# A change to a kernel

A Trainium2 kernel in raw Bass. Each change is traced through the code before it is run; then its result is given, and at the end why.

## The inputs

From the reference program:

~~~python
kernel_name = 'mk_macaron_d1_jaxref_r8_d97eaf'
_drawn_inputs = setup_inputs
def setup_inputs(seed: int=0):
    np.random.seed(seed)
    _w = jnp.asarray
    def _L0_attn_setup():
        import jax, jax.numpy as jnp
        import numpy as np
        HIDDEN = 128
        TILE = 128
        key = jax.random.key(seed)
        ks = jax.random.split(key, 9)
        B, S, D = (2, 512, HIDDEN)
        s = 1.0 / np.sqrt(D)
        return {'batch': jax.random.normal(ks[0], (B, S, D), jnp.float32), 'Wq': jax.random.normal(ks[1], (D, D), jnp.float32) * s, 'bq': jax.random.normal(ks[2], (D,), jnp.float32) * 0.01, 'Wk': jax.random.normal(ks[3], (D, D), jnp.float32) * s, 'bk': jax.random.normal(ks[4], (D,), jnp.float32) * 0.01, 'Wv': jax.random.normal(ks[5], (D, D), jnp.float32) * s, 'bv': jax.random.normal(ks[6], (D,), jnp.float32) * 0.01, 'Wo': jax.random.normal(ks[7], (D, D), jnp.float32) * s, 'bo': jax.random.normal(ks[8], (D,), jnp.float32) * 0.01}
    _L0_attn_in = _L0_attn_setup()
    def _L0_ffn_setup():
        import jax, jax.numpy as jnp
        import numpy as np
        TOP_K = 2
        E = 8
        D = 128
        F = 256
        B, S = (2, 128)
        key = jax.random.key(seed)
        ks = jax.random.split(key, 8)
        sc = 0.02
        return {'x_bsD': jax.random.normal(ks[0], (B, S, D), dtype=jnp.float32), 'router_DE': jax.random.normal(ks[1], (D, E), dtype=jnp.float32) * sc, 'w_in_shared_FD': jax.random.normal(ks[2], (F, D), dtype=jnp.float32) * sc, 'w_out_shared_DF': jax.random.normal(ks[3], (D, F), dtype=jnp.float32) * sc, 'w_swiglu_FD': jax.random.normal(ks[4], (F, D), dtype=jnp.float32) * sc, 'w_in_eDF': jax.random.normal(ks[5], (E, D, F), dtype=jnp.float32) * sc, 'w_swiglu_eDF': jax.random.normal(ks[6], (E, D, F), dtype=jnp.float32) * sc, 'w_out_eFD': jax.random.normal(ks[7], (E, F, D), dtype=jnp.float32) * sc}
    _L0_ffn_in = _L0_ffn_setup()
    _d = {'L0_attn_batch': _L0_attn_in['batch'], 'L0_attn_Wq': _L0_attn_in['Wq'], 'L0_attn_bq': _L0_attn_in['bq'], 'L0_attn_Wk': _L0_attn_in['Wk'], 'L0_attn_bk': _L0_attn_in['bk'], 'L0_attn_Wv': _L0_attn_in['Wv'], 'L0_attn_bv': _L0_attn_in['bv'], 'L0_attn_Wo': _L0_attn_in['Wo'], 'L0_attn_bo': _L0_attn_in['bo'], 'L0_ffn_router_DE': _L0_ffn_in['router_DE'], 'L0_ffn_w_in_shared_FD': _L0_ffn_in['w_in_shared_FD'], 'L0_ffn_w_out_shared_DF': _L0_ffn_in['w_out_shared_DF'], 'L0_ffn_w_swiglu_FD': _L0_ffn_in['w_swiglu_FD'], 'L0_ffn_w_in_eDF': _L0_ffn_in['w_in_eDF'], 'L0_ffn_w_swiglu_eDF': _L0_ffn_in['w_swiglu_eDF'], 'L0_ffn_w_out_eFD': _L0_ffn_in['w_out_eFD']}
    _x0 = _d['L0_attn_batch']
    _d['L0_attn_batch'] = jax.random.normal(jax.random.fold_in(jax.random.key(seed), 1), (16, 512, 128), dtype=_x0.dtype)
    del _x0
    return _d
def setup_inputs(seed=0):
    import zlib
    import numpy as np
    out = dict(_drawn_inputs(seed))
    spreads = {}
    factors = {'L0_attn_bq': 8.0,
     'L0_attn_bk': 8.0,
     'L0_attn_bv': 5.242,
     'L0_attn_bo': 5.433,
     'L0_ffn_router_DE': 8.0,
     'L0_ffn_w_in_shared_FD': 6.836,
     'L0_ffn_w_out_shared_DF': 6.76,
     'L0_ffn_w_swiglu_FD': 6.826,
     'L0_ffn_w_in_eDF': 8.0,
     'L0_ffn_w_swiglu_eDF': 8.0,
     'L0_ffn_w_out_eFD': 8.0}
    for name, (base, spread) in spreads.items():
        noise = np.random.default_rng([zlib.crc32(name.encode()), seed]).standard_normal(out[name].shape)
        drawn = base * np.exp(spread * noise) if base else spread * noise
        out[name] = jnp.asarray(drawn.astype(out[name].dtype))
    for name, factor in factors.items():
        out[name] = (out[name] * factor).astype(out[name].dtype)
    return out
~~~

## The kernel

This version passes the check below. Parts that the changes do not touch are left out, as marked.

~~~python
from contextlib import ExitStack
import concourse.bass as bass
from concourse import mybir
F32 = mybir.dt.float32
F32R = mybir.dt.float32r
BF16 = mybir.dt.bfloat16
I32 = mybir.dt.int32
U32 = mybir.dt.uint32
ACT = mybir.ActivationFunctionType
ALU = mybir.AluOpType
AXX = mybir.AxisListType.X
P = 128
BT = 4
TOPK = 2
EPS = 1e-5
ds = bass.ds
# ... lines 17 to 27 left out
def macaron(nc, batch, wq, bq, wk, bk, wv, bv, wo, bo, router, w_in_sh, w_out_sh, w_sw_sh,
            w_in_e, w_sw_e, w_out_e, out):
    B, S, D = batch.shape
# ... lines 31 to 33 left out
    NB = T // BT
# ... lines 35 to 38 left out
    CAP = N + 2 * P
    SLOTS = 8
    XB = 8
    NT = TOPK * T // 2 + E - 1
    NW = -(-NT // SLOTS)
    NTAB = NW * SLOTS
    DUMMY = 8
    assert NTAB - TOPK * T // 2 <= DUMMY
    AT_DEST, AT_GATE = D, D + 1
    ROW = D + 2
    PADS = TOPK * N
    SCALE = float(D) ** -0.5
    SENT = BT * TOPK * 16
    RB = 4
    AB = 3
    YBUFS = 4
    EARLY = 2
    GROUPS = [(0, 1), (1, 4), (4, 8), (8, 12), (12, 16)]
    LAST_OF = {hi - 1: g for g, (lo, hi) in enumerate(GROUPS)}
    FIRST_OF = {lo: g for g, (lo, hi) in enumerate(GROUPS)}
    x_t = batch.rearrange("b (j p) d -> p (b j) d", p=P)
    out_t = out.rearrange("b (j p) d -> p (b j) d", p=P)
    pairs = nc.dram_tensor("pairs", [E * CAP + DUMMY * 2 * P, ROW], F32).ap()
    results = nc.dram_tensor("results", [PADS + (E + DUMMY) * 2 * P, D], F32).ap()
    results_t = results[0:PADS, :].rearrange("(k t p) d -> p k t d", k=TOPK, p=P)
    with ExitStack() as ctx:
        def sb(name, shape, dt=F32, mem=ctx):
            return mem.enter_context(nc.sbuf_tensor(name, shape, dt))
        def sem(name):
            return ctx.enter_context(nc.semaphore(name))
        def sems(name, n):
            return [sem(f"{name}{i}") for i in range(n)]
        bank = [ctx.enter_context(nc.psum_tensor(f"bank{i}", [P, 512], F32)) for i in range(8)]
        X = sb("X", [P, T, D])
        XTR = sb("XTR", [P, N])
        WE = sb("WE", [P, E * 4 * F], F32R)
        WOE = sb("WOE", [P, E * FC * D])
        SHH = sb("SHH", [P, 2 * F], F32R)
        SHL = sb("SHL", [P, 2 * F], F32R)
        WOS = sb("WOS", [P, FC, D])
        WT = sb("WT", [P, 3, D])
        RT = sb("RT", [P, E])
        bq_s = sb("bq_s", [P, 1])
        bk_s = sb("bk_s", [P, 1])
        bias2 = sb("bias2", [2, 2, D], F32R)
        one2 = sb("one2", [2, P], F32R)
        ident = sb("ident", [P, P])
        before = sb("before", [P, P], BF16)
        ones = sb("ones", [P, P], BF16)
        expert_no = sb("expert_no", [P, E])
        region = sb("region", [P, E])
        next_row = sb("next_row", [P, E])
        dest = sb("dest", [P, TOPK, T], I32)
        pad_rows = sb("pad_rows", [P, 2 * E, ROW])
        pad_at = sb("pad_at", [1, E], I32)
        eps_c = sb("eps_c", [P, 1])
        ints = sb("ints", [P, E * 2], I32)
        tile_no = sb("tile_no", [1, NTAB])
        places = sb("places", [1, SLOTS])
        upto = sb("upto", [1, E, E])
        tile_i = sb("tile_i", [1, NTAB], I32)
        expert_of = sb("expert_of", [1, NTAB])
        row_of = sb("row_of", [1, NTAB], I32)
        words_f = sb("words_f", [1, NW])
        words_of = sb("words_of", [1, NW], I32)
        tcnt = sb("tcnt", [1, 4, E])
        tcnt_i = sb("tcnt_i", [1, 2, E], I32)
        tee = sb("tee", [1, E, E])
        tot_t = sb("tot_t", [1, 3, NTAB])
        tbl_s = sb("tbl", [1, NTAB, E])
        SC = sb("SC", [P, BT, E])
        TOP = sb("TOP", [P, 2, BT, 8])
        TOPI = sb("TOPI", [P, BT, 8], U32)
        TNH = sb("TNH", [P, 2, BT, TOPK])
        HOT = sb("HOT", [P, BT, TOPK, E])
        HOTB = sb("HOTB", [P, BT, E], BF16)
        RANK = sb("RANK", [P, BT, E])
        PICK = sb("PICK", [P, BT, TOPK, E])
        POS = sb("POS", [P, RB, BT, TOPK], U32)
        vec = sem("vector_steps")
        act_s = sem("scalar_steps")
        pool_s = sem("pool_steps")
        k = dict((n, sem(n)) for n in (
            "router_loaded weights_loaded small_loaded bias_loaded prep_turned prep_split prep_folded prep_done consts "
            "table_done pads_known pads_written padded "
            "std1 stats1 normed xt_turned xt_copied xt_split scored topped gate_raw gated picked ranked "
            "rank_taken pay1 pay2 placed up0 up1 silu0 silu1 hid0 hid1 down shared_added xt_high weights_high "
            "xs_scaled xs_turned xs_high xs_low e_weights e_up0 e_up1 e_silu e_hid e_down e_out "
            "summed a_added a_stats a_log a_rstd a_shift a_normed a_turned a_copied q_made k_made v_made "
            "q_ready k_ready v_ready weighed updated r_stats r_log r_rstd kept_split combined").split())
        x_loaded = sems("x_loaded", len(GROUPS))
        y_loaded = sems("y_loaded", 2)
        yf_loaded = sems("yf_loaded", YBUFS)
        scattered1 = sems("scattered1_", RB)
        scattered2 = sems("scattered2_", AB)
        xs_loaded = sems("xs_loaded", XB)
        y_sent = sems("y_sent", XB)
        stored = sems("stored", 2)
        s_made = sems("s_made", BT)
        m_ready = sems("m_ready", BT)
        probs_ready = sems("probs_ready", BT)
        scaled = sems("scaled", 2)
        p_turned = sems("p_turned", BT)
        p_copied = sems("p_copied", BT)
        av_made = sems("av_made", BT)
        def x_block(b):
            return X[:, BT * b:BT * b + BT, :]
        def x_tile(b, j):
            return X[:, BT * b + j:BT * b + j + 1, :]
        def chunk(ap, j):
            return ap[:, j * P:(j + 1) * P]
        vec_at = [0]
        def pe_rank(pe, n, to):
            pe.wait_ge(k["picked"], n + 1)
            if n:
                pe.wait_ge(k["rank_taken"], n)
            rk = to[:, 64:64 + BT * E]
            hot = HOTB[:, :, :].rearrange("p j e -> p (j e)")
            pe.matmul(rk, before[:, :], hot, start=True, stop=False)
            for s in range(1, BT):
                pe.matmul(rk[:, s * E:], ones[:, :], hot[:, 0:(BT - s) * E], start=False, stop=(s == BT - 1))
            tot = to[:, 64 + BT * E:64 + (BT + 1) * E]
            for j in range(BT):
                mm = pe.matmul(tot, ones[:, :], hot[:, j * E:(j + 1) * E], start=(j == 0), stop=(j == BT - 1))
            mm.then_inc(k["ranked"], 1)
        def pe_turn(pe, n, pay, to):
            pe.wait_ge(k["normed"], n + 1)
            for j in range(BT):
                mm = pe.transpose(chunk(to, j), pay[:, 0, j, 0:D], ident[:, :])
            mm.then_inc(k["xt_turned"], 1)
        def pe_score(pe, n, xt):
            pe.wait_ge(k["xt_copied"], n + 1)
            if n:
                pe.wait_ge(k["topped"], n)
            for j in range(BT):
                mm = pe.matmul(bank[1][:, j * E:(j + 1) * E], chunk(xt, j), RT[:, :], start=True, stop=True)
            mm.then_inc(k["scored"], 1)
        def dve_top(dve, st, n):
            dve.wait_ge(k["scored"], n + 1)
            st.did(dve.tensor_copy(SC[:, :, :].rearrange("p j e -> p (j e)"), bank[1][:, 0:BT * E]))
            st.settle()
            for j in range(BT):
                ins = dve.max(TOP[:, n % 2, j, :], SC[:, j, :])
            ins.then_inc(k["topped"], 1)
        def dve_pick(dve, st, n):
            dve.wait_ge(k["topped"], n + 1)
            for j in range(BT):
                ins = dve.max_index(TOPI[:, j, :], TOP[:, n % 2, j, :], SC[:, j, :])
            st.did(ins)
            st.settle()
            st.did(dve.tensor_tensor(HOT[:, :, :, :],
                                     TOPI[:, :, 0:TOPK].unsqueeze(3).to_broadcast([P, BT, TOPK, E]),
                                     expert_no[:, :].unsqueeze(1).unsqueeze(1).to_broadcast([P, BT, TOPK, E]),
                                     ALU.is_equal))
            st.settle()
            dve.tensor_tensor(HOTB[:, :, :], HOT[:, :, 0, :], HOT[:, :, 1, :], ALU.add).then_inc(k["picked"], 1)
        def dve_place(dve, st, n, buf, ranks):
            dve.wait_ge(k["ranked"], n + 1)
            st.did(dve.tensor_tensor(RANK[:, :, :], ranks[:, 64:64 + BT * E].rearrange("p (j e) -> p j e", e=E),
                                     next_row[:, :].unsqueeze(1).to_broadcast([P, BT, E]), ALU.add))
            st.settle()
            dve.tensor_tensor(next_row[:, :], ranks[:, 64 + BT * E:64 + (BT + 1) * E], next_row[:, :], ALU.add)\
                .then_inc(k["rank_taken"], 1)
            st.did(dve.tensor_tensor(PICK[:, :, :, :], HOT[:, :, :, :],
                                     RANK[:, :, :].unsqueeze(2).to_broadcast([P, BT, TOPK, E]), ALU.mult))
            st.settle()
            with nc.allow_low_precision(reason="row numbers: whole, below 2^24"):
                dve.tensor_reduce(POS[:, buf, :, :], PICK[:, :, :, :], AXX, ALU.add).then_inc(k["placed"], 1)
        def pool_scatter(pool, n, buf, pay, sent):
            pool.wait_ge(k["pay1"], n + 1)
            pool.wait_ge(k["gated"], n + 1)
            pool.wait_ge(k["placed"], n + 1)
            for j in range(BT):
                for c in range(TOPK):
                    pool.indirect_dma_start(pairs, bass.IndirectOffsetOnAxis(ap=POS[:, buf, j, c:c + 1], axis=0),
                                            pay[:, c, j, :], None).then_inc(sent, 16)
        def dve_table_ends(dve, st, ffn):
# ... lines 216 to 224 left out
            st.did(dve.tensor_copy(tiles, tcnt_i[:, 1, :]))
            st.settle()
            st.did(dve.tensor_tensor(tee[:, :, :], upto[:, :, :], tiles.unsqueeze(1).to_broadcast([1, E, E]), ALU.mult))
            st.settle()
            st.did(dve.tensor_reduce(ends, tee[:, :, :], AXX, ALU.add))
            st.settle()
        def dve_table_experts(dve, st):
            ends, ex = tcnt[:, 2, :], tot_t[:, 0, :]
            st.did(dve.tensor_tensor(tbl_s[:, :, :], tile_no[:, :].unsqueeze(2).to_broadcast([1, NTAB, E]),
                                     ends.unsqueeze(1).to_broadcast([1, NTAB, E]), ALU.is_ge))
            st.settle()
            st.did(dve.tensor_reduce(ex, tbl_s[:, :, :], AXX, ALU.add))
            st.settle()
        def dve_table_rows(dve, st):
            tbl, tiles = tbl_s[:, :, :], tcnt[:, 1, :]
            ex, gone, row = tot_t[:, 0, :], tot_t[:, 1, :], tot_t[:, 2, :]
            st.did(dve.tensor_tensor(tbl, tbl, tiles.unsqueeze(1).to_broadcast([1, NTAB, E]), ALU.mult))
            st.did(dve.tensor_scalar(expert_of[:, :], ex, float(E - 1), None, ALU.min))
            st.settle()
            st.did(dve.tensor_reduce(gone, tbl, AXX, ALU.add))
            st.did(dve.tensor_tensor(expert_of[:, :].rearrange("a (r u) -> a r u", u=SLOTS),
                                     expert_of[:, :].rearrange("a (r u) -> a r u", u=SLOTS),
                                     places[:, :].unsqueeze(1).to_broadcast([1, NW, SLOTS]), ALU.mult))
            st.settle()
            st.did(dve.tensor_tensor(row, tile_no[:, :], gone, ALU.subtract))
            st.did(dve.tensor_scalar(ex, ex, float(CAP), None, ALU.mult))
            st.did(dve.tensor_reduce(words_f[:, :], expert_of[:, :].rearrange("a (r u) -> a r u", u=SLOTS), AXX, ALU.add))
            st.settle()
            st.did(dve.scalar_tensor_tensor(out=row_of[:, :], in0=row, scalar=float(2 * P), in1=ex,
                                            op0=ALU.mult, op1=ALU.add))
            st.did(dve.tensor_copy(words_of[:, :], words_f[:, :]))
            st.settle()
            dve.tensor_copy(next_row[:, :], region[:, :]).then_inc(k["table_done"], 1)
        def dve_table(dve, st, ffn):
            dve_table_ends(dve, st, ffn)
            dve_table_experts(dve, st)
            dve_table_rows(dve, st)
        def sp_pad(sp, ffn):
            sp.wait_ge(k["pads_known"], ffn + 1)
            sp.wait_ge(k["consts"], 2)
            pads = [sp.alloc_register(f"pad{ffn}_{e}") for e in range(E)]
            sp.reg_load(pads, pad_at[0:1, :])
            for e in range(E):
                row = sp.snap(pads[e], min_val=e * CAP, max_val=e * CAP + N)
                sp.dma_start(pairs[ds(row, 2 * P), :].rearrange("(h p) r -> p h r", p=P), pad_rows[:, 2 * e:2 * e + 2, :]).then_inc(k["padded"], 16)
            sp.wait_ge(k["padded"], 16 * E * (ffn + 1))
        with ExitStack() as mem, nc.Block() as block:
            PAY = sb("PAY1", [P, RB, TOPK, BT, ROW], mem=mem)
            XT1 = XTR[:, 0:RB * W].rearrange("p (r w) -> p r w", r=RB)
            XTH = sb("XTH1", [P, RB, W], F32R, mem=mem)
            XTL = sb("XTL1", [P, RB, W], F32R, mem=mem)
            SSG = sb("SSG1", [P, FC, W], mem=mem)
            HID = sb("HID1", [P, 3, FC * W], mem=mem)
            stage = sb("stage", [P, E * 2 * F], mem=mem)
            wst = sb("wst", [P, 6, D], mem=mem)
            wqo = sb("wqo", [P, 4, D], mem=mem)
            SHT = sb("SHT", [P, 2 * F], mem=mem)
            bv2 = sb("bv2", [P, 2], mem=mem)
            bias_in = sb("bias_in", [2, 2, D], mem=mem)
            bias_hi = sb("bias_hi", [2, 2, D], F32R, mem=mem)
            bias_lo = sb("bias_lo", [2, 2, D], mem=mem)
            spare_a = sb("spare_a", [P, len(GROUPS)], mem=mem)
            ST = sb("ST1", [P, T, 6], mem=mem)
            MV = sb("MV1", [P, T, 2], mem=mem)
            SD = sb("SD1", [P, T], mem=mem)
            RST = sb("RST1", [P, T], mem=mem)
            @block.sync
            def _(sp):
                for g in range(2):
                    lo, hi = GROUPS[g]
                    sp.dma_start(X[:, BT * lo:BT * hi, :], x_t[:, BT * lo:BT * hi, :]).then_inc(x_loaded[g], 16)
                small = k["small_loaded"]
                sp.dma_start(wst[:, 0:2, :], w_in_sh.rearrange("(c p) d -> p c d", p=P)).then_inc(small, 16)
                sp.dma_start(wst[:, 2:4, :], w_sw_sh.rearrange("(c p) d -> p c d", p=P)).then_inc(small, 16)
                sp.dma_start(wst[:, 4:6, :].rearrange("p c d -> p (c d)"), w_out_sh).then_inc(small, 16)
                for n, w in enumerate((wq, wk, wv, wo)):
                    sp.dma_start(wqo[:, n, :], w).then_inc(small, 16)
                for g in range(2, len(GROUPS)):
                    lo, hi = GROUPS[g]
                    sp.dma_start(X[:, BT * lo:BT * hi, :], x_t[:, BT * lo:BT * hi, :]).then_inc(x_loaded[g], 16)
# ... lines 305 to 315 stand in the diff
            def _(pool):
                st = Steps(pool, pool_s)
                for m, v in ((ident, 0.0), (before, 1.0), (ones, 1.0), (eps_c, EPS)):
                    ins = pool.memset(m[tuple(slice(None) for _ in m.shape)], v)
                    if m is not eps_c:
                        st.did(ins)
                ins.then_inc(k["prep_done"], 1)
                st.settle()
                st.did(pool.affine_select(out=ident[:, :], in_=ident[:, :], compare_op=ALU.not_equal, fill=1.0,
                                          base=0, pattern=[[-1, P]], channel_multiplier=1))
                st.did(pool.affine_select(out=before[:, :], in_=before[:, :], compare_op=ALU.is_gt, fill=0.0,
                                          base=0, pattern=[[1, P]], channel_multiplier=-1))
                st.did(pool.iota(ints[:, E:2 * E], pattern=[[1, E]], base=0, channel_multiplier=0))
                st.did(pool.iota(ints[:, 0:E], pattern=[[CAP, E]], base=0, channel_multiplier=0))
                st.did(pool.iota(dest[:, :, :], pattern=[[N, TOPK], [P, T]], base=0, channel_multiplier=1))
                st.settle()
                st.did(pool.tensor_copy(expert_no[:, :], ints[:, E:2 * E]))
                st.did(pool.tensor_copy(region[:, :], ints[:, 0:E]))
                st.did(pool.tensor_copy(next_row[:, :], ints[:, 0:E]))
                st.settle()
                pool.memset(pad_rows[:, :, :], 0.0).then_inc(k["prep_done"], 1)
                pool.wait_ge(k["prep_done"], 2)
                st.did(pool.iota(ints[:, :], pattern=[[P, 2 * E]], base=PADS + 2 * E * P, channel_multiplier=1))
                st.settle()
                pool.tensor_copy(pad_rows[:, :, D:D + 1].bitcast(I32), ints[:, :].unsqueeze(2)).then_inc(k["consts"], 1)
                st.did(pool.memset(upto[:, :, :], 1.0))
                st.did(pool.iota(tile_i[:, :], pattern=[[1, NTAB]], base=0, channel_multiplier=0))
                for u in range(SLOTS):
                    st.did(pool.memset(places[:, u:u + 1], float(E ** u)))
                st.settle()
                st.did(pool.affine_select(out=upto[:, :, :], in_=upto[:, :, :], compare_op=ALU.is_ge, fill=0.0,
# ... lines 347 to 366 stand in the diff
                        st.settle()
                        pool.tensor_copy(pad_rows[:, :, D:D + 1].bitcast(I32), ints[:, :].unsqueeze(2))\
                            .then_inc(k["consts"], 1)
                for s in scattered1:
                    pool.wait_ge(s, SENT * NB // RB)
            @block.scalar
            def _(act):
                act.dma_start(RT[:, :], router).then_inc(k["router_loaded"], 16)
                for n in range(2):
                    act.dma_start(bv2[:, n:n + 1], bv.rearrange("(d a) -> d a", a=1)).then_inc(k["bias_loaded"], 16)
                    act.dma_start(bias_in[n:n + 1, 1, :], bo.rearrange("(a d) -> a d", a=1)).then_inc(k["bias_loaded"], 16)
                act.dma_start(bq_s[:, :], bq.rearrange("(d a) -> d a", a=1)).then_inc(k["bias_loaded"], 16)
                act.dma_start(bk_s[:, :], bk.rearrange("(d a) -> d a", a=1)).then_inc(k["bias_loaded"], 16)
                def deviation(g):
                    lo, hi = BT * GROUPS[g][0], BT * GROUPS[g][1]
                    act.wait_ge(k["stats1"], GROUPS[g][1])
                    act.activation(SD[:, lo:hi], MV[:, lo:hi, 1], ACT.Sqrt, bias=eps_c[:, :]).then_inc(k["std1"], 1)
                    act.activation(spare_a[:, g:g + 1], eps_c[:, :], ACT.Silu)
                def copy(b):
                    act.wait_ge(k["xt_turned"], b + 1)
                    if b >= RB:
                        act.wait_ge(k["xt_split"], b - RB + 1)
                    act.activation(XT1[:, b % RB, :], bank[0][:, :], ACT.Copy).then_inc(k["xt_copied"], 1)
                def high(b):
                    if b >= RB:
                        act.wait_ge(k["up1"], b - RB + 1)
                    act.activation(XTH[:, b % RB, :], bank[0][:, :], ACT.Copy).then_inc(k["xt_high"], 1)
                def gate(b):
                    act.wait_ge(k["topped"], b + 1)
                    act.activation(TNH[:, b % 2, :, :], TOP[:, b % 2, :, 0:TOPK], ACT.Tanh, scale=0.5)\
                       .then_inc(k["gate_raw"], 1)
                def silu(b, c):
                    act.wait_ge(k[f"up{c}"], b + 1)
                    act.activation(SSG[:, c, :], bank[2 + 2 * c][:, :], ACT.Silu).then_inc(k[f"silu{c}"], 1)
                act.wait_ge(k["prep_done"], 2)
                deviation(0)
                act.wait_ge(k["bias_loaded"], 6 * 16)
                act.activation(bq_s[:, :], bq_s[:, :], ACT.Copy, scale=SCALE).then_inc(act_s, 1)
                for i in range(-2, NB):
                    if 0 <= i + 1 < NB:
                        high(i + 1)
                    if i + 5 >= GROUPS[1][1] and i + 5 in LAST_OF:
                        deviation(LAST_OF[i + 5])
                    if 0 <= i < NB:
                        silu(i, 0)
                    if 0 <= i + 1 < NB:
                        gate(i + 1)
                    if 0 <= i + 2 < NB:
                        copy(i + 2)
                    if i == -2:
                        deviation(1)
                    if 0 <= i < NB:
                        silu(i, 1)
                    if i == 6:
                        act.wait_ge(k["weights_loaded"], 48)
                        act.activation(WE[:, :].rearrange("p (e h f) -> p e h f", e=E, h=2)[:, :, 0, :],
                                       stage[:, :].rearrange("p (e f) -> p e f", e=E), ACT.Copy).then_inc(k["weights_high"], 1)
            @block.vector
            def _(dve):
                st = Steps(dve, vec)
                def moments(b):
                    if b in FIRST_OF:
                        dve.wait_ge(x_loaded[FIRST_OF[b]], 16)
                    for j in range(BT):
                        ins = dve.bn_stats(ST[:, BT * b + j, :], x_tile(b, j).rearrange("p a d -> p (a d)"))
                    st.did(ins)
                    st.settle()
                    for j in range(BT):
                        ins = dve.bn_aggr(MV[:, BT * b + j, :], ST[:, BT * b + j, :])
                    ins.then_inc(k["stats1"], 1)
                def inverse(g):
                    lo, hi = BT * GROUPS[g][0], BT * GROUPS[g][1]
                    dve.wait_ge(k["std1"], g + 1)
                    st.did(dve.reciprocal(RST[:, lo:hi], SD[:, lo:hi]))
                    st.settle()
                def norm(b):
                    if b in FIRST_OF:
                        inverse(FIRST_OF[b])
                    if b >= RB:
                        dve.wait_ge(scattered1[b % RB], SENT * (b // RB))
                    for j in range(BT):
                        t = BT * b + j
                        ins = dve.tensor_scalar(PAY[:, b % RB, 0, j:j + 1, 0:D], x_tile(b, j), MV[:, t, 0:1],
                                                RST[:, t:t + 1], ALU.subtract, ALU.mult)
                    ins.then_inc(k["normed"], 1)
                def gate(b):
                    dve.wait_ge(k["gate_raw"], b + 1)
                    dve.tensor_copy(PAY[:, b % RB, :, :, AT_DEST:AT_DEST + 1].bitcast(I32),
                                    dest[:, :, BT * b:BT * b + BT].unsqueeze(3))
                    dve.tensor_scalar(PAY[:, b % RB, :, :, AT_GATE:AT_GATE + 1],
                                      TNH[:, b % 2, :, :].rearrange("p j c -> p c j").unsqueeze(3),
                                      0.5, 0.5, ALU.mult, ALU.add).then_inc(k["gated"], 1)
                def low(b):
                    dve.wait_ge(k["xt_high"], b + 1)
                    if b >= RB:
                        dve.wait_ge(k["up1"], b - RB + 1)
                    dve.tensor_tensor(XTL[:, b % RB, :], XT1[:, b % RB, :], XTH[:, b % RB, :].bitcast(F32),
# ... lines 464 to 504 left out
                def weights_low(part):
                    dve.wait_ge(k["weights_high"], 1)
                    two = slice(part * E // 4, (part + 1) * E // 4)
# ... lines 508 to 511 left out
                for i in range(-2, NB + 3):
# ... lines 513 to 528 left out
                    if 0 <= i + 1 < NB:
                        low(i + 1)
                        gate(i + 1)
                        dve_place(dve, st, i + 1, (i + 1) % RB, bank[7])
# ... lines 533 to 547 left out
            def _(pe):
                def up(b, c):
# ... lines 550 to 557 left out
                    for g in range(2):
                        ps = bank[2 + 2 * c + g]
                        w = slice(g * F + c * P, g * F + (c + 1) * P)
                        pe.matmul(ps[:, :], SHL[:, w], XTH[:, b % RB, :], start=True, stop=False)
                        pe.matmul(ps[:, :], SHH[:, w], XTL[:, b % RB, :], start=False, stop=False)
                        mm = pe.matmul(ps[:, :], SHH[:, w], XTH[:, b % RB, :], start=False, stop=True)
# ... lines 564 to 574 left out
                def turn(b):
                    if b:
                        pe.wait_ge(k["xt_high"], b)
                    pe_turn(pe, b, PAY[:, b % RB, :, :, :], bank[0])
# ... lines 579 to 594 left out
                for i in range(-2, NB + 3):
# ... lines 596 to 603 left out
                    if 0 <= i + 1 < NB:
                        if i + 1 == 0:
                            pe.wait_ge(k["router_loaded"], 16)
                        pe_score(pe, i + 1, XT1[:, (i + 1) % RB, :])
# ... lines 608 to 615 left out
        def pe_shared(pe, lo, hi, KH, KL, HID):
            for i in range(lo - 1, hi):
                if i + 1 < hi:
                    b = i + 1
                    for c in range(FC):
                        pe.wait_ge(k["kept_split"], b + 1)
                        pe.wait_ge(k[f"hid{c}"], NB + b)
                        for g in range(2):
                            ps = bank[2 + 2 * c + g]
                            w = slice(g * F + c * P, g * F + (c + 1) * P)
# ... lines 626 to 667 left out
        def experts(ffn):
            done = NT * ffn
            with ExitStack() as mem, nc.Block() as block:
# ... lines 671 to 719 left out
                def _(pool):
                    for i in range(NT):
                        u = slot(i)
                        pool.wait_ge(k["e_out"], done + i + 1)
                        for j in range(2):
                            pool.indirect_dma_start(
                                results, bass.IndirectOffsetOnAxis(ap=XS[:, u, j, AT_DEST:AT_DEST + 1].bitcast(U32), axis=0),
# ... lines 727 to 730 left out
                def _(sp):
                    rows = [sp.alloc_register(f"row{ffn}_{i}") for i in range(SLOTS)]
                    for r in range(NW):
                        sp.reg_load(rows, row_of[0:1, r * SLOTS:(r + 1) * SLOTS])
                        for u in range(min(SLOTS, NT - r * SLOTS)):
                            row = sp.snap(rows[u], min_val=0, max_val=E * CAP + (DUMMY - 1) * 2 * P)
                            i = r * SLOTS + u
                            if turns(i):
                                sp.wait_ge(y_sent[slot(i)], 32 * turns(i))
                            sp.dma_start(XS[:, slot(i), :, :], pairs[ds(row, 2 * P), :].rearrange("(j p) r -> p j r", p=P))\
# ... lines 741 to 772 left out
                def _(pe):
                    pe.wait_ge(k["table_done"], ffn + 1)
                    no = Numbers(pe, "pe")
                    def up(i):
# ... lines 777 to 779 left out
                        for g in range(2):
                            for c in range(FC):
                                w = slice(g * F + c * P, g * F + (c + 1) * P)
# ... lines 783 to 814 left out
        with ExitStack() as mem, nc.Block() as block:
            PAY = sb("PAY2", [P, AB, TOPK, BT, ROW], mem=mem)
            Y2 = sb("Y2", [P, 2, TOPK, BT, D], mem=mem)
# ... lines 818 to 839 left out
            GE = sb("GE", [P, 2, BT, TOPK], mem=mem)
# ... lines 841 to 846 left out
            def _(sp):
                for b in range(NB):
                    if b >= 2:
                        sp.wait_ge(k["a_added"], b - 1)
                    for c in range(TOPK):
                        sp.dma_start(Y2[:, b % 2, c, :, :], results_t[:, c, BT * b:BT * b + BT, :])\
                            .then_inc(y_loaded[b % 2], 16)
                sp_pad(sp, 1)
            @block.gpsimd
            def _(pool):
# ... lines 857 to 864 left out
                def second(b, h):
                    half = slice(h * BT // 2, (h + 1) * BT // 2)
                    if h == 0:
                        pool.wait_ge(k["normed"], NB + b + 1)
                        pool.tensor_copy(PAY[:, b % AB, :, :, AT_DEST:AT_DEST + 1].bitcast(I32),
                                         dest[:, :, BT * b:BT * b + BT].unsqueeze(3))
                    pool.tensor_copy(PAY[:, b % AB, 1, half, 0:D], PAY[:, b % AB, 0, half, 0:D])\
                        .then_inc(k["pay2"], 1)
                def scatter(b, j):
                    if j == 0:
                        pool.wait_ge(k["gated"], NB + b + 1)
                        pool.wait_ge(k["placed"], NB + b + 1)
                    if j % 2 == 0:
                        pool.wait_ge(k["pay2"], 2 * b + j // 2 + 1)
                    for c in range(TOPK):
                        pool.indirect_dma_start(pairs, bass.IndirectOffsetOnAxis(ap=POS[:, b % AB, j, c:c + 1], axis=0),
                                                PAY[:, b % AB, c, j, :], None).then_inc(scattered2[b % AB], 16)
                for i in range(-8, NB):
                    if 0 <= i < NB:
                        second(i, 0)
# ... lines 885 to 887 left out
                    if 0 <= i < NB:
                        scatter(i, 1)
                        second(i, 1)
# ... lines 891 to 898 left out
            def _(dve):
# ... lines 900 to 952 left out
                def norm(b):
# ... lines 954 to 956 left out
                    for j in range(BT):
                        ins = dve.tensor_scalar(PAY[:, b % AB, 0, j:j + 1, 0:D], x_tile(b, j), MR[:, b % 4, j, 0:1],
                                                RR[:, b % 4, j:j + 1], ALU.subtract, ALU.mult)
                    ins.then_inc(k["normed"], 1)
# ... lines 961 to 964 left out
                def gate(b):
# ... lines 966 to 968 left out
                    dve.reciprocal(PAY[:, b % AB, :, :, AT_GATE:AT_GATE + 1],
                                   GE[:, b % 2, :, :].rearrange("p j c -> p c j").unsqueeze(3)).then_inc(k["gated"], 1)
# ... lines 971 to 1028 left out
            def _(act):
# ... lines 1030 to 1085 left out
                def deviation_r(b):
                    act.wait_ge(k["r_stats"], b + 1)
                    act.activation(LR[:, :], MR[:, b % 4, :, 1], ACT.Ln, bias=eps_c[:, :]).then_inc(k["r_log"], 1)
                    if b >= 4:
                        act.wait_ge(k["normed"], NB + b - 3)
# ... lines 1091 to 1095 left out
                def gate(b):
                    act.wait_ge(k["topped"], NB + b + 1)
                    if b >= 2:
                        act.wait_ge(k["gated"], NB + b - 1)
                    act.activation(GE[:, b % 2, :, :], TOP[:, b % 2, :, 0:TOPK], ACT.Exp, scale=-1.0)\
# ... lines 1101 to 1146 left out
            def _(pe):
# ... lines 1148 to 1210 left out
                def turn_kept(b):
# ... lines 1212 to 1215 left out
                    pe_turn(pe, NB + b, PAY[:, b % AB, :, :, :], bank[3])
# ... lines 1217 to 1220 left out
                def early_up(b, c):
                    pe.wait_ge(k["kept_split"], b + 1)
                    pe.wait_ge(k[f"hid{c}"], NB + b)
                    for g in range(2):
                        ps = bank[EARLY_BANKS[c][g]]
                        w = slice(g * F + c * P, g * F + (c + 1) * P)
# ... lines 1227 to 1284 left out
        with ExitStack() as mem, nc.Block() as block:
            YF = sb("YF", [P, YBUFS, TOPK, BT, D], mem=mem)
# ... lines 1287 to 1291 left out
            def _(sp):
                for b in range(NB + 3):
                    if b < NB:
                        if b >= YBUFS:
                            sp.wait_ge(k["combined"], b - YBUFS + 1)
                        for c in range(TOPK):
                            sp.dma_start(YF[:, b % YBUFS, c, :, :], results_t[:, c, BT * b:BT * b + BT, :])\
                                .then_inc(yf_loaded[b % YBUFS], 16)
                    if b >= 3:
                        sp.wait_ge(k["combined"], b - 2)
                        sp.dma_start(out_t[:, BT * (b - 3):BT * (b - 2), :], x_block(b - 3)).then_inc(stored[b % 2], 16)
                for s in stored:
                    sp.wait_ge(s, 16 * NB // 2)
# ... lines 1305 to 1348 left out
~~~

## The check

Each version is built for the chip and then run in the instruction-level simulator with its race detector on. The run must end, and the outputs must be finite and agree with the reference within bounds. A version can fail by a data race, a semaphore race, a deadlock, NaN or inf, wrong values, a read of memory that it has not written, or a refusal by the build. The simulator fills memory that was never written with NaN and refuses most reads of bytes that still belong to an earlier tile. The race detector takes semaphore waits and drains, with what follows from them, as order. Queue order serves between TensorE's matmuls and transposes, except in the row-tile case below; on another engine it does not order a compute instruction's write after an earlier compute instruction's read, whatever the distance. It also counts as data races, when nothing orders them, two engines on one PSUM bank and 32-partition quadrant, reads included; two matmuls from different row tiles of one tiling mode into one bank and quadrant; and two Pool instructions in which different Q7 cores both read or both write the same 16 partitions, the cores being counted from each operand's start partition. A wait on an engine's compute instruction covers its earlier compute instructions. Most reads of SBUF or PSUM bytes last written under another tensor's name are refused, padding included.

## Change 1, to the kernel above

~~~diff
--- before.py
+++ after.py
@@ -305,11 +305,18 @@
                 sp.wait_ge(k["consts"], 1)
                 sp.dma_start(pairs[E * CAP:E * CAP + DUMMY * 2 * P, :].rearrange("(e p) r -> p e r", p=P),
                              pad_rows[:, :, :]).then_inc(k["pads_written"], 16)
+                def second(b):
+                    sp.wait_ge(k["normed"], b + 1)
+                    sp.dma_start(PAY[:, b % RB, 1, :, 0:D], PAY[:, b % RB, 0, :, 0:D]).then_inc(k["pay1"], 16)
+                for b in range(3):
+                    second(b)
                 st3 = stage[:, :].rearrange("p (e g f) -> p e g f", e=E, g=2)
                 sp.dma_start(st3[:, :, 0, :], w_in_e.rearrange("e d f -> d e f")).then_inc(k["weights_loaded"], 16)
                 sp.dma_start(st3[:, :, 1, :], w_sw_e.rearrange("e d f -> d e f")).then_inc(k["weights_loaded"], 16)
                 sp.dma_start(WOE[:, :].rearrange("p (e c d) -> p e c d", e=E, c=FC),
                              w_out_e.rearrange("e (c p) d -> p e c d", p=P)).then_inc(k["weights_loaded"], 16)
+                for b in range(3, NB):
+                    second(b)
                 sp.wait_ge(k["weights_loaded"], 48)
                 sp_pad(sp, 0)
             @block.gpsimd
@@ -347,20 +354,14 @@
                                           base=0, pattern=[[1, E], [-1, E]], channel_multiplier=0))
                 st.did(pool.tensor_copy(tile_no[:, :], tile_i[:, :]))
                 for b in range(NB):
-                    for h in range(2):
-                        half = slice(h * BT // 2, (h + 1) * BT // 2)
-                        if h == 0:
-                            pool.wait_ge(k["normed"], b + 1)
-                        pool.tensor_copy(PAY[:, b % RB, 1, half, 0:D], PAY[:, b % RB, 0, half, 0:D]).then_inc(k["pay1"], 1)
-                        if h == 0:
-                            pool.wait_ge(k["gated"], b + 1)
-                            pool.wait_ge(k["placed"], b + 1)
-                        pool.wait_ge(k["pay1"], 2 * b + h + 1)
-                        for j in range(h * BT // 2, (h + 1) * BT // 2):
-                            for c in range(TOPK):
-                                pool.indirect_dma_start(
-                                    pairs, bass.IndirectOffsetOnAxis(ap=POS[:, b % RB, j, c:c + 1], axis=0),
-                                    PAY[:, b % RB, c, j, :], None).then_inc(scattered1[b % RB], 16)
+                    pool.wait_ge(k["gated"], b + 1)
+                    pool.wait_ge(k["placed"], b + 1)
+                    pool.wait_ge(k["pay1"], 16 * (b + 1))
+                    for j in range(BT):
+                        for c in range(TOPK):
+                            pool.indirect_dma_start(
+                                pairs, bass.IndirectOffsetOnAxis(ap=POS[:, b % RB, j, c:c + 1], axis=0),
+                                PAY[:, b % RB, c, j, :], None).then_inc(scattered1[b % RB], 16)
                     if b == 1:
                         pool.wait_ge(k["pads_written"], 16)
                         st.did(pool.iota(ints[:, :], pattern=[[P, 2 * E]], base=PADS, channel_multiplier=1))
~~~

### Trace

1. The hunks in order.
 - Hunk 1, the sync queue of the first block. It adds `second(b)`: a wait on `k["normed"]` for b + 1, then a DMA from `PAY[:, b % RB, 0, :, 0:D]` to `PAY[:, b % RB, 1, :, 0:D]` that adds 16 to `k["pay1"]`. Trips 0 to 2 sit before the three expert weight loads, and trips 3 to NB-1 after them, ahead of `sp.wait_ge(k["weights_loaded"], 48)` and `sp_pad(sp, 0)`.
 - Hunk 2, the Pool queue. It drops the two half copies per block, their `normed` wait and the `pay1` waits of 2b+h+1. One wait `pool.wait_ge(k["pay1"], 16 * (b + 1))` now precedes all eight scatters of a block.

2. Sizes: B=16, S=512, P=128 give T=64 and NB=16. RB=4, TOPK=2, BT=4, and SENT = 4*2*16 = 128. A block has eight scatters of 16, which is 128 on `scattered1[b % 4]`.

3. Operand legality of the new DMA. Both sides are SBUF, F32, shape [128, 4, 128], with partitions in dim 0. Later dims step by ROW=130 elements inside the partition, and the innermost run is contiguous. There is no cast, so a DMA from the sync engine is allowed. Source and destination differ in the TOPK index, so they do not overlap. Each partition has four runs of 512 bytes, far below the descriptor limit. This place is clean.

4. Who writes the source before the read? DVE `norm(b)` writes `PAY[:, b % RB, 0, j:j + 1, 0:D]` for j=0..3, and `ins.then_inc(k["normed"], 1)` is on the last. Sync waits for b+1. A wait on an engine's compute instruction covers its earlier compute instructions, so all four tiles are present. The destination's columns D and D+1 are written by `gate(b)` on DVE and lie outside 0:D. The DMA and `gate` therefore touch disjoint bytes.

5. Can the DMA for block 4 overwrite slot 0 while the scatters of block 0 still read it? `norm(4)` waits `scattered1[0]` for SENT*1 = 128, all eight scatters of block 0. Sync's `second(4)` waits for `normed` 5, which comes after that. Block 15 reuses slot 3 after `scattered1[3]` reaches 384, the scatters of blocks 3, 7 and 11. Slot reuse is ordered on the side of the scatters.

6. Could the sync queue now stall something it must feed? `second(0)` to `second(2)` need `normed` 3. That needs X groups 0 and 1 (blocks 0 to 3), whose DMAs are issued first, plus the statistics and `deviation(0)`, `deviation(1)` on ScalarE. ScalarE waits for `prep_done` 2 from Pool's preamble, which does not depend on sync. The first three `norm` calls wait on no scatter because b < RB. The weight loads then go out.

7. `second(3)` onward: ScalarE waits for `weights_loaded` 48 only at i == 6, and sync issues those loads before `second(3)`. `norm(4)` needs the scatters of block 0, which need `pay1` 16, already issued. Pool at b == 1 needs `pads_written` 16, issued before `second(0)`; its second `consts` increment is needed only in `sp_pad`, at the end. No cycle shows in the printed lines. The DVE schedule lines are left out, so the exact placement of `norm` in the loop is not visible.

8. Now the count on `pay1`. Pool waits 16 for block 0, 32 for block 1, 128 for block 7, 256 for block 15. Sixteen DMAs of 16 make 256, so the totals agree. Is each threshold reachable only by the right DMAs?

9. Sync issues `second(0)` once `normed` is 1, and `second(1)` once `normed` is 2. Between them sync has no wait on `pay1`. `norm(1)` on DVE writes slot 1 and waits on no scatter and not on `pay1`. Nothing printed orders the issue of `second(1)` after the completion of `second(0)`, or after Pool's wait for 16. Both DMAs can be in flight and both add to the same semaphore.

10. The Trainium skill, "DMA: Bandwidth & Descriptors", says that the 16 of a DMA is up to 16 separate +1 writes from engines that finish independently. It adds that completion is not FIFO per issuing engine, and that two DMAs in flight on one semaphore let a wait pass before the earlier one has landed. Here 10 increments from DMA 0 and 6 from DMA 1 satisfy `wait_ge(pay1, 16)`. Pool can then scatter `PAY[:, 0, 1, j, :]` while part of it is unwritten.

11. Does another wait of Pool shut this? `gated` 1 and `placed` 1 come from DVE, from chains through the transpose, scoring and ranks. None includes the completion of `second(0)`. They also place no upper limit on `second(1)`, which hangs only on `normed` 2.

12. Middle trip, b=7: Pool waits for 128. `second(8)` needs `norm(8)`, which waits `scattered1[0]` for 256, the scatters of block 4. That leaves the DMAs for blocks 5, 6, 7 and 8 without mutual order, so up to four can overlap. Last trip, b=15: the threshold 256 is the total, so that wait alone is exact. The other fifteen are mixed.

13. How do neighbouring counts avoid this? `weights_loaded` 48, `bias_loaded` 96 and `padded` 128 are waited at the full total of what is issued. `scattered1` has one semaphore per slot, and its next batch follows a completed wait. `pay1` has neither property. The removed Pool copies added 1 each from one engine, and each was waited for before the next.

14. Weighing. The intermediate waits on `pay1` can be met by different increments on any schedule where two copies are unordered, which the code permits from block 0 on. The scatter read against the DMA write is the same missing order seen as a data race, reached only through that ambiguous wait. Legality, slot reuse and progress closed. The forecast is a semaphore race on `pay1`, with a data race on `PAY` as the lesser alternative.

Verdict before the run: it fails with a semaphore race (chance of passing: 5 in 100).

### Result

The version failed with a semaphore race.

~~~text
SemaphoreRace: Pool (I-203) waits for semaphore $129 pay1 >= 16, which can be met by SP (I-67) (incremented it to 16) and also by SP (I-69) (incremented it to 32): on hardware the wait may pass after either.
~~~

## Trying a fix

Steps 9 and 10 found this fault: Pool's wait for `pay1` >= 16 (I-203) can count SP's copy I-67, meant for 16, or I-69, meant for 32. The repair must order each copy's issue after the previous copy's completion, which covers all sixteen thresholds.

~~~diff
--- before.py
+++ after.py
@@ -308,4 +308,6 @@
                 def second(b):
                     sp.wait_ge(k["normed"], b + 1)
+                    if b:
+                        sp.wait_ge(k["pay1"], 16 * b)
                     sp.dma_start(PAY[:, b % RB, 1, :, 0:D], PAY[:, b % RB, 0, :, 0:D]).then_inc(k["pay1"], 16)
                 for b in range(3):
~~~

Copy b now starts only after 16*b increments, all from copies 0 to b-1. Its increments therefore follow those counted by Pool's wait for 16*b, so no threshold mixes two copies. The new wait hangs only on copies already issued, so no cycle arises, and no semaphore is added. What remains is a second fault hidden in left-out lines, such as a wait on the DVE side. That risk looks small. Chance of passing: 90 in 100.

The patched version passed the check.

The pass confirms that the added wait, `sp.wait_ge(k["pay1"], 16 * b)`, removes the ambiguity and closes no cycle; the patched version was not run on a chip. It cures the fault with more order than needed: copies into different slots can no longer overlap, and the weight loads wait for two copies to land. The repair did not have to order each copy after the one before: by the printed lines, one semaphore for each slot would also serve, since `norm(b + 4)` waits for scatters that follow Pool's wait for copy b. The helper `pool_scatter`, uncalled in the printed lines, still waits for `pay1` at `n + 1` and needs mending before use.

## Why change 1 failed

The deciding rule comes from the Trainium skill's DMA page: a DMA's 16 is made of separate increments, and while two DMAs in flight share a semaphore, the later one's increments can fill the count before the earlier one's data has landed. Before the change, Pool's own copies each added 1, and Pool waited for each before issuing the next. A chip could scatter rows of `PAY[:, 0, 1, j, :]` before they land: harm by the skill page, not run.

The trace in hindsight. The forecast was right, by the real cause. Steps 9 and 10 decided it, and step 12's reading that the last threshold alone is exact holds: 16 copies of 16 make 256. Step 14 was wrong to call slot reuse closed. Step 5 looked only at the scatters; `norm(b + 4)` is ordered after the read of copy b only through Pool's ambiguous wait, so it could overwrite the source too early. Step 12's limit of four overlapping copies is not sound either, because it takes Pool's wait for 80 as proof that copy 4 has landed.

The result settles step 11's point for block 0: `gated` and `placed` did not order the copies. Step 7's freedom from a cycle leaned on left-out DVE lines; the patched version, which keeps the waits on `normed` and adds one on `pay1`, ran to its end and supports it. The data race that step 14 named as the lesser alternative was not reported in either run.

To carry over. When an engine's copy, waited for one by one, becomes a DMA issued ahead of its consumer, check that a second DMA on the same semaphore is ordered after the landing of the first or after the consumer's wait for it. If it is ordered after neither, a total short of the full sum does not identify which copy has landed.
